# A change to a kernel

A Trainium2 kernel in raw Bass. Each change is traced through the code before it is run; then its result is given, and at the end why.

## The inputs

From the reference program:

~~~python
kernel_name = 'mk_xattn_ffn_d2_seqx_r4_321b9f'
~~~

The reference program's inputs, by name, type and shape:

~~~text
x: float32 [4, 512, 512]
ctx_2048: float32 [4, 64, 512]
mask_BxS2_bk0: bool [4, 64]
L0_ffn_ln1_w: float32 [512]
L0_ffn_ln2_w: float32 [512]
L0_ffn_kv_d_w: float32 [512, 128]
L0_ffn_q_d_w: float32 [512, 128]
L0_ffn_k_u_w: float32 [128, 256]
L0_ffn_v_u_w: float32 [128, 512]
L0_ffn_q_u_w: float32 [128, 256]
L0_ffn_rope_k_w: float32 [512, 256]
L0_ffn_rope_q_w: float32 [128, 256]
L0_ffn_o_w: float32 [512, 512]
L0_ffn_sh_gate: float32 [512, 256]
L0_ffn_sh_up: float32 [512, 256]
L0_ffn_sh_down: float32 [256, 512]
L0_ffn_r_gate: float32 [7, 512, 256]
L0_ffn_r_up: float32 [7, 512, 256]
L0_ffn_r_down: float32 [7, 256, 512]
L0_ffn_router_w: float32 [512, 7]
L0_ffn_router_b: float32 [7]
L1_ffn_router_w: float32 [32, 512]
L1_ffn_w_gate: float32 [32, 512, 192]
L1_ffn_w_up: float32 [32, 512, 192]
L1_ffn_w_down: float32 [32, 192, 512]
~~~

## The kernel

This version passes the check below. Parts that the changes do not touch are left out, as marked.

~~~python
# ... lines 1 to 7 stand in the diff
TOKENS = BATCH * SEQ
TILES = TOKENS // P
TPB = SEQ // P
DC = D // P
KEYS = 64
HEADS, HD = 16, 32
ROT = HD // 2
LAT = 128
EPS = 1e-5
SPARE = P
BLOCKS = TOKENS // P
RING = 4
# ... lines 20 to 25 stand in the diff
                  ("cos", TPB * ROT), ("sin", TPB * ROT // 2), ("expert", 32), ("offset0", 8),
                  ("offset1", 32), ("token", TILES), ("tile", 2)]:
    CONST[_name] = (_at, _at + _n)
    _at += _n
CONST_COLS = _at
class Moe:
    def __init__(self, name, experts, routed, top, inner, scaling):
# ... lines 33 to 37 left out
        self.tiles = -(-most // GROUP) * GROUP
# ... lines 39 to 42 left out
        self.cols = DC * self.up + len(self.fc) * D
MOE0 = Moe("moe0", 8, 7, 2, 256, 8.0)
MOE1 = Moe("moe1", 32, 32, 8, 192, 1.0)
class Steps:
    def __init__(self, eng, sem, base=0, passed=None):
        self.eng, self.sem, self.base, self.passed, self.n = eng, sem, base, passed, 0
    def did(self, ins):
        ins.then_inc(self.sem, 1)
        self.n += 1
    def wait(self):
        self.eng.wait_ge(self.sem, self.base + self.n)
    def hold(self):
        hold(self.eng, self.sem, self.base + self.n, self.passed)
    def run(self, ins):
        self.did(ins)
        self.wait()
# ... lines 59 to 66 left out
def build(nc, a, out, stop=None, debug=None):
    ctx = ExitStack()
    def sb(name, shape, dt=F32):
        return ctx.enter_context(nc.sbuf_tensor(name, shape, dt))
    def sem(name):
        return ctx.enter_context(nc.semaphore(name))
    with ctx:
# ... lines 74 to 77 left out
            "psum": ctx.enter_context(nc.psum_tensor("psum", [P, 8, 512], F32)),
# ... lines 79 to 83 left out
        for moe in (MOE0, MOE1):
            n = moe.name
            dram[n] = {
                "rows": nc.dram_tensor(f"{n}_rows", (TOKENS + SPARE, D), F32, kind="Internal").ap(),
                "sum": nc.dram_tensor(f"{n}_sum", (TOKENS + SPARE, D), F32, kind="Internal").ap(),
                "slots": nc.dram_tensor(f"{n}_slots", (moe.blocks * P, 2), F32, kind="Internal").ap(),
# ... lines 90 to 107 left out
def dump(nc, debug, d, before, moe):
    with nc.semaphore("dumped") as s, nc.Block() as block:
        @block.sync
        def _(sp):
            sp.dma_start(debug[0], d["rows"]).then_inc(s, 16)
            sp.dma_start(debug[1], d["sum"]).then_inc(s, 16)
# ... lines 114 to 119 left out
        "prob": sb(f"{moe.name}_prob", [P, TPB, max(n, 8)]), "logit": sb(f"{moe.name}_logit", [P, TPB, n]),
# ... lines 121 to 127 left out
def choose(nc, steps, r, moe, c, token, before, masked):
# ... lines 129 to 138 left out
    steps.wait()
    steps.did(v.tensor_copy(r["chosen"][:, :, :], r["index"][:, :, 0:k]))
    steps.did(v.reciprocal(r["total"][:, :, :], r["total"][:, :, :]))
    steps.wait()
# ... lines 143 to 149 left out
    for t in range(TPB):
        ins = v.tensor_tensor(before[:, t + 1, :], before[:, t, :], r["mask"][:, t, :], ALU.add)
        if t < TPB - 1:
            steps.run(ins)
    ins.then_inc(masked, 1)
# ... lines 155 to 158 left out
        nc.tensor.matmul(o, c["earlier"], r["mask"][:, t, :], start=True, stop=False)
        last = nc.tensor.matmul(o, m["ones"][:, :], before[:, t, :], start=False, stop=True)
    return last
def slots(nc, steps, r, moe, c, m, before, bank, offset):
# ... lines 163 to 166 left out
    steps.wait()
# ... lines 168 to 171 left out
    steps.wait()
# ... lines 173 to 178 left out
def front(nc, a, m, c, dram, s_init):
    ctx = ExitStack()
    with ctx:
        def sb(name, shape, dt=F32):
            return ctx.enter_context(nc.sbuf_tensor(name, shape, dt))
        def sem(name):
            return ctx.enter_context(nc.semaphore(name))
        ps, x, ctx_sb = m["psum"], m["x"], m["ctx"]
        GH = P // HD
        w_kvd, w_qd = sb("w_kvd", [P, DC, LAT]), sb("w_qd", [P, DC, LAT])
        w_kr = sb("w_kr", [P, DC, D // 2])
        w_q = sb("w_q", [LAT, D])
        w_ku, w_vu = sb("w_ku", [LAT, D // 2]), sb("w_vu", [LAT, D])
        w_o = sb("w_o", [P, DC, D])
        w_rt = sb("w_rt", [P, DC, MOE0.routed])
        bias_rt = sb("bias_rt", [P, MOE0.routed])
        ln1, ln2 = sb("ln1", [P, D]), sb("ln2", [P, D])
        ctx_heads = sb("ctx_heads", [P, BATCH, DC, GH * KEYS])
# ... lines 197 to 203 stand in the diff
        y, z = sb("y", [P, TPB, D]), sb("z", [P, TPB, D])
        z_t = sb("z_t", [P, DC, SEQ])
        kv_d, q_d = sb("kv_d", [LAT, SEQ]), sb("q_d", [LAT, SEQ])
        v_sb = sb("v_sb", [P, TPB, D])
        qk = sb("qk", [P, 2, 2 * HEADS, HD])
        rot_a, rot_b = sb("rot_a", [P, 2 * HEADS, ROT]), sb("rot_b", [P, 2 * HEADS, ROT])
        q_t, k_t = sb("q_t", [P, DC, SEQ]), sb("k_t", [P, DC, SEQ])
        neg_top = sb("neg_top", [P, 2, 2])
# ... lines 212 to 224 stand in the diff
        block = ctx.enter_context(nc.Block())
        @block.sync
        def _(sp):
            sp.dma_start(m["const"][:, :], a["const"]).then_inc(S["const"], 16)
            for half in range(2):
                sp.dma_start(ctx_sb[half * KEYS:(half + 1) * KEYS, :, :],
# ... lines 231 to 249 left out
            with sp.Fori(0, BATCH) as b:
                sp.wait_ge(S["hn"], TPB * (b + 1))
                sp.dma_start(r0["sum"][bass.ds(b * SEQ, SEQ), :].rearrange("(t p) d -> p t d", p=P), acc[:, :, :]).then_inc(S["rows_out"], 16)
                sp.dma_start(r0["rows"][bass.ds(b * SEQ, SEQ), :].rearrange("(t p) d -> p t d", p=P), hn[:, :, :]).then_inc(S["rows_out"], 16)
                hold(sp, S["rows_out"], 32 * (b + 1), m["passed"]["sp"])
        @block.gpsimd
        def _(pool):
# ... lines 257 to 263 left out
            g.memset(r["prob"][:, :, :], -1.0).then_inc(S["ones_set"], 1)
            pool.wait_ge(S["ones_set"], 1)
            pool.wait_ge(s_init, 96)
            with pool.Fori(0, BATCH) as b:
                own = Steps(pool, S["pool"], b * 4)
                pool.wait_ge(S["eps0"], b + 1)
                g.tensor_tensor(rstd[:, 0:1], var_e[:, 0:1], m["power"][:, 0:1], ALU.pow).then_inc(S["rstd0"], 1)
                pool.wait_ge(S["var1"], b + 1)
                own.run(g.tensor_tensor(rstd[:, :], var_e[:, :], m["power"][:, 0:TPB], ALU.pow))
                own.run(g.tensor_tensor(rms[:, :], rstd[:, :], rstd[:, :], ALU.mult))
                own.run(g.tensor_tensor(rms[:, :], rms[:, :], mv[:, :, 1], ALU.mult))
                own.run(g.tensor_tensor(rms[:, :], rms[:, :], m["eps"][:, :], ALU.add))
                g.tensor_tensor(rms[:, :], rms[:, :], m["power"][:, 0:TPB], ALU.pow).then_inc(S["rstd1"], 1)
                assert own.n == 4
                pool.wait_ge(S["var2"], b + 1)
                g.tensor_tensor(rms[:, :], var_e[:, :], m["power"][:, 0:TPB], ALU.pow).then_inc(S["rms2"], 1)
# ... lines 280 to 296 stand in the diff
                for j in range(2):
                    sc.activation(att0_t[:, 4 * j:4 * j + 4, :].rearrange("p c q -> p (c q)"), ps[:, 4 + j, :], ACT.Copy).then_inc(S["p0_ts"], 1)
                for t in range(TPB):
                    act.wait_ge(S["zt"], b * TPB + t + 1)
                    sc.activation(z_t[:, :, t * P:(t + 1) * P], ps[:, t, :].rearrange("p (c q) -> p c q", q=P), ACT.Copy).then_inc(S["zts"], 1)
                act.wait_ge(S["kvd"], b + 1)
                sc.activation(kv_d[:, :], ps[:, 4, :], ACT.Copy).then_inc(S["kvds"], 1)
                for t in range(TPB):
                    i = t % 2
                    act.wait_ge(S["pp"], b * TPB + t + 1)
                    if t >= 2:
                        act.wait_ge(S["qkt"], b * TPB + t - 1)
                    sc.activation(qk[:, i, :, 0:ROT], ps[:, 2 * i, :].rearrange("p (h e) -> p h e", e=ROT), ACT.Copy).then_inc(S["qkp"], 1)
                    act.wait_ge(S["pv_"], b * TPB + t + 1)
# ... lines 311 to 335 stand in the diff
                        act.wait_ge(S["logit"], b * TPB + t - 1)
                    sc.activation(hn_t[:, t % 2, :, :].rearrange("p c q -> p (c q)"), ps[:, 4 + t % 2, :], ACT.Copy).then_inc(S["hnts"], 1)
                act.wait_ge(S["lgs"], b + 1)
                sc.activation(r["logit"][:, :, :], r["logit"][:, :, :], ACT.Exp, scale=-1.0).then_inc(S["lge"], 1)
        DVE_STEPS = 115
        @block.vector
        def _(dve):
            v = nc.vector
            dve.wait_ge(S["const"], 48)
            pre = Steps(dve, S["acts"])
# ... lines 346 to 351 stand in the diff
                for b in range(BATCH):
                    last = v.tensor_copy(ctx_pairs[rows, b, :, half * HD:(half + 1) * HD], pairs[rows, b, :, half, :])
            for b in range(BATCH):
                dve.wait_ge(S["ctxt"], b + 1)
                for g in range(GH):
                    rows = slice(g * HD, (g + 1) * HD)
                    v.tensor_copy(ctx_heads[rows, b, :, g * KEYS:(g + 1) * KEYS],
                                  ps[rows, b, 0:DC * KEYS].rearrange("p (c k) -> p c k", k=KEYS))
# ... lines 360 to 363 left out
            with dve.Fori(0, BATCH) as b:
                own = Steps(dve, S["dve"], b * DVE_STEPS, m["passed"]["dve"])
                def stats_of(src, t):
                    own.did(v.bn_stats(stats[:, t, :], src))
                    own.hold()
                    own.did(v.bn_aggr(mv[:, t, :], stats[:, t, :]))
                xq = tile_at(x, b * TPB + TPB - 1)
                stats_of(xq, 0)
# ... lines 372 to 378 stand in the diff
                    own.did(v.tensor_tensor(xt, xt, ps[:, 3, :], ALU.add))
                dve.wait_ge(S["s0"], b + 1)
                s2 = ps[:, 1:3, :].rearrange("p a (h k) -> p (a h) k", k=KEYS)
                own.run(v.scalar_tensor_tensor(att0[:, :, :], s2, HD ** -0.5, c["allowed"].unsqueeze(1).to_broadcast([P, HEADS, KEYS]), ALU.mult, ALU.mult))
                own.run(v.tensor_tensor(att0[:, :, :], att0[:, :, :], c["barred"].unsqueeze(1).to_broadcast([P, HEADS, KEYS]), ALU.add))
                own.run(v.tensor_reduce(top0[:, :], att0[:, :, :], AX.X, ALU.max))
                v.tensor_tensor(att0[:, :, :], att0[:, :, :], top0[:, :].unsqueeze(2).to_broadcast([P, HEADS, KEYS]), ALU.subtract).then_inc(S["shift0"], 1)
                dve.wait_ge(S["e0"], b + 1)
                own.run(v.tensor_reduce(sum0[:, :], att0[:, :, :], AX.X, ALU.add))
                own.run(v.reciprocal(sum0[:, :], sum0[:, :]))
                v.tensor_tensor(att0[:, :, :], att0[:, :, :], sum0[:, :].unsqueeze(2).to_broadcast([P, HEADS, KEYS]), ALU.mult).then_inc(S["p0"], 1)
# ... lines 390 to 394 left out
                own.wait()
                v.tensor_scalar(var_e[:, :], mv[:, :, 1], EPS, None, ALU.add).then_inc(S["var1"], 1)
                dve.wait_ge(S["rstd1"], b + 1)
                for t in range(TPB):
                    own.run(v.tensor_scalar(y[:, t, :], tile_at(x, b * TPB + t), mv[:, t, 0:1], rstd[:, t:t + 1], ALU.subtract, ALU.mult))
                    v.scalar_tensor_tensor(z[:, t, :], y[:, t, :], rms[:, t:t + 1], ln1[:, :], ALU.mult, ALU.mult).then_inc(S["z"], 1)
                dve.wait_ge(S["qd"], b + 1)
                v.tensor_copy(q_d[:, :], ps[:, 5, :]).then_inc(S["qds"], 1)
                for t in range(TPB):
# ... lines 404 to 406 left out
                    cos = c["cos"][:, t * ROT:(t + 1) * ROT].unsqueeze(1).to_broadcast([P, 2 * HEADS, ROT])
                    sin = c["sin"][:, t * ROT // 2:(t + 1) * ROT // 2].unsqueeze(1).to_broadcast([P, 2 * HEADS, ROT // 2])
                    own.did(v.tensor_tensor(rot_a[:, :, :], src, cos, ALU.mult))
                    own.did(v.tensor_tensor(rot_b[:, :, 0:ROT // 2], src[:, :, ROT // 2:ROT], sin, ALU.mult))
                    own.did(v.tensor_tensor(rot_b[:, :, ROT // 2:ROT], src[:, :, 0:ROT // 2], sin, ALU.mult))
                    own.wait()
                    if t >= 2:
                        dve.wait_ge(S["qkt"], b * TPB + t - 1)
                    own.did(v.tensor_tensor(qk[:, i, :, ROT:ROT + ROT // 2], rot_a[:, :, 0:ROT // 2], rot_b[:, :, 0:ROT // 2], ALU.subtract))
                    v.tensor_tensor(qk[:, i, :, ROT + ROT // 2:HD], rot_a[:, :, ROT // 2:ROT], rot_b[:, :, ROT // 2:ROT], ALU.add).then_inc(S["qkr"], 1)
# ... lines 417 to 450 stand in the diff
                own.run(v.tensor_tensor(var_e[:, :], mv[:, :, 0], mv[:, :, 0], ALU.mult))
                v.scalar_tensor_tensor(var_e[:, :], var_e[:, :], EPS, mv[:, :, 1], ALU.add, ALU.add).then_inc(S["var2"], 1)
                dve.wait_ge(S["rms2"], b + 1)
                for t in range(TPB):
                    v.scalar_tensor_tensor(hn[:, t, :], h[:, t, :], rms[:, t:t + 1], ln2[:, :], ALU.mult, ALU.mult).then_inc(S["hn"], 1)
                dve.wait_ge(S["logit"], b * TPB + TPB)
                n = MOE0.routed
                v.tensor_tensor(r["logit"][:, :, :], ps[:, 6, 0:TPB * 8].rearrange("p (t e) -> p t e", e=8)[:, :, 0:n],
                                bias_rt[:, :].unsqueeze(1).to_broadcast([P, TPB, n]), ALU.add).then_inc(S["lgs"], 1)
                dve.wait_ge(S["lge"], b + 1)
                own.run(v.tensor_scalar(r["logit"][:, :, :], r["logit"][:, :, :], 1.0, None, ALU.add))
# ... lines 462 to 464 left out
                dve.wait_ge(S["ranked"], b + 1)
                slots(nc, own, r, MOE0, c, m, m["before0"], 7, c["offset0"][:, 0:n]).then_inc(S["slotted"], 1)
                dve.wait_ge(S["scattered"], 16 * TPB * MOE0.top * (b + 1))
                dve.wait_ge(S["rows_out"], 32 * (b + 1))
                assert own.n == DVE_STEPS, own.n
        @block.tensor
        def _(pe):
            mm, tr = nc.tensor.matmul, nc.tensor.transpose
            ident = c["ident"]
            pe.wait_ge(S["const"], 48)
            for b in range(BATCH):
                for k in range(DC):
                    last = tr(ps[:, b, k * KEYS:(k + 1) * KEYS], ctx_sb[0:KEYS, b, k * P:(k + 1) * P], ident[0:KEYS, 0:KEYS])
                last.then_inc(S["ctxt"], 1)
            pe.wait_ge(S["ctxts"], BATCH)
            pe.wait_ge(S["ones_set"], 1)
            pe.wait_ge(S["weights"], 16 * 12)
            with pe.Fori(0, BATCH) as b:
                def four(bank, src):
                    for k in range(DC):
                        last = tr(ps[:, bank, k * P:(k + 1) * P], src[:, k * P:(k + 1) * P], ident)
# ... lines 486 to 492 stand in the diff
                              ctx_heads[:, bass.ds(b, 1), k, :].rearrange("p a n -> p (a n)"), start=True, stop=True)
                last.then_inc(S["s0"], 1)
                pe.wait_ge(S["p0"], b + 1)
                flat = att0[:, :, :].rearrange("p h k -> p (h k)")
                for j in range(HEADS // 2):
                    last = tr(ps[:, 4 + j // 4, (j % 4) * P:(j % 4 + 1) * P], flat[:, j * P:(j + 1) * P], ident)
                last.then_inc(S["p0_t"], 1)
                pe.wait_ge(S["p0_ts"], 2 * (b + 1))
                for j in range(HEADS // 2):
# ... lines 502 to 504 left out
                for t in range(TPB):
                    pe.wait_ge(S["z"], b * TPB + t + 1)
                    four(t, z[:, t, :]).then_inc(S["zt"], 1)
# ... lines 508 to 514 left out
                def project(t):
# ... lines 516 to 519 left out
                    mm(ps[:, 2 * i, 256:512], kv_d[:, q], w_ku[:, :], start=True, stop=True).then_inc(S["pp"], 1)
# ... lines 521 to 524 left out
                    mm(ps[:, 6 + i, :], kv_d[:, q], w_vu[:, :], start=True, stop=True).then_inc(S["pv_"], 1)
                project(0)
                for t in range(TPB):
# ... lines 528 to 531 left out
                    if t >= 1:
                        pe.wait_ge(S["qts"], b * TPB + t)
                        pe.wait_ge(S["kts"], b * TPB + t)
                    flat = qk[:, t % 2, :, :].rearrange("p h e -> p (h e)")
                    four(4, flat[:, 0:D])
                    four(5, flat[:, D:2 * D]).then_inc(S["qkt"], 1)
# ... lines 538 to 590 stand in the diff
                    if t >= 2:
                        pe.wait_ge(S["hnts"], b * TPB + t - 1)
                    four(4 + t % 2, hn[:, t, :]).then_inc(S["hnt"], 1)
                    pe.wait_ge(S["hnts"], b * TPB + t + 1)
                    for k in range(DC):
                        last = mm(ps[:, 6, t * 8:t * 8 + MOE0.routed], hn_t[:, t % 2, k, :], w_rt[:, k, :], start=(k == 0), stop=(k == DC - 1))
                    last.then_inc(S["logit"], 1)
                pe.wait_ge(S["masked"], b + 1)
                places(nc, r, MOE0, c, m, m["before0"], 7).then_inc(S["ranked"], 1)
                pe.wait_ge(S["scattered"], 16 * TPB * MOE0.top * (b + 1))
def mixture(nc, a, m, c, d, moe, before, out):
    ctx = ExitStack()
    with ctx:
        def sb(name, shape, dt=F32):
            return ctx.enter_context(nc.sbuf_tensor(f"{moe.name}_{name}", shape, dt))
        def sem(name):
            return ctx.enter_context(nc.semaphore(f"{moe.name}_{name}"))
        ps = m["psum"]
        E, N, G, I = moe.experts, moe.tiles, moe.groups, moe.inner
        full, n_fc = E * BLOCKS, len(moe.fc)
        ident = c["ident"]
# ... lines 612 to 619 left out
        pair_i, pair = sb("pair_i", [P, G], I32), sb("pair", [P, G, 2])
# ... lines 621 to 624 left out
        rows = [sb(f"rows{u}", [P, D]) for u in range(GROUP)]
# ... lines 626 to 632 left out
        S = {n: sem(n) for n in ("counted chain tiled blocks flipped tables listed ready copied rt rts up silu "
                                 "hidden ht hts down res added stored").split()}
# ... lines 635 to 642 left out
        def _(sp):
# ... lines 644 to 670 left out
            if out is not None:
                sp.wait_ge(S["added"], 16 * N)
                sp.dma_start(out.rearrange("b s d -> (b s) d"), d["sum"][0:TOKENS, :]).then_inc(S["stored"], 16)
                sp.wait_ge(S["stored"], 16)
        @block_.gpsimd
        def _(pool):
# ... lines 677 to 682 left out
            def gather(t, u):
# ... lines 684 to 688 left out
                pool.indirect_dma_start(rows[u][:, :], None, d["rows"], bass.IndirectOffsetOnAxis(idx[u][:, :], 0)).then_inc(gathered[u], 16)
            def tiles(g, last):
                for u in range(GROUP):
# ... lines 692 to 697 left out
                    pool.indirect_dma_start(d["sum"], bass.IndirectOffsetOnAxis(idx[u][:, :], 0), res[u % RESULTS][:, :], None,
                                            compute_op=ALU.add).then_inc(S["added"], 16)
# ... lines 700 to 704 left out
        def _(act):
            sc = nc.scalar
            def flip(t, u):
# ... lines 708 to 710 left out
                sc.activation(rows_t[i][:, :, :].rearrange("p c q -> p (c q)"), ps[:, i, :], ACT.Copy).then_inc(S["rts"], 1)
            def silu(t, u):
# ... lines 713 to 715 left out
                sc.activation(gate[i][:, :], ps[:, 2 + i, 0:I], ACT.Silu).then_inc(S["silu"], 1)
            def tiles(g, last):
                for u in range(GROUP):
# ... lines 719 to 725 left out
                    sc.activation(res[u % RESULTS][:, :], ps[:, 5 + i, :], ACT.Copy, scale=weight[:, bass.ds(t, 1)]).then_inc(S["res"], 1)
# ... lines 727 to 732 left out
        def _(dve):
# ... lines 734 to 754 left out
            v.tensor_scalar(block[:, :], block_f[:, :], float(full), None, ALU.add).then_inc(S["blocks"], 1)
            own.wait()
            own.run(v.tensor_scalar(pair_i[:, :], pair_i[:, :], RING - 1, None, ALU.bitwise_and))
            own.did(v.tensor_copy(pair[:, :, 0], pair_i[:, :]))
            v.tensor_copy(pair[:, :, 1], begun[:, :]).then_inc(S["tiled"], 1)
# ... lines 760 to 763 left out
            own.wait()
# ... lines 765 to 775 left out
            def tiles(g, last):
                for u in range(GROUP):
# ... lines 778 to 780 left out
                    v.tensor_tensor(hid[i][:, :], gate[i][:, :], ps[:, 2 + i, I:2 * I], ALU.mult).then_inc(S["hidden"], 1)
# ... lines 782 to 784 left out
        def _(pe):
            mm, tr = nc.tensor.matmul, nc.tensor.transpose
            mm(ps[:, 0, 0:moe.routed], m["ones"][:, :], before[:, TPB, :], start=True, stop=True).then_inc(S["counted"], 1)
# ... lines 788 to 815 left out
            def tiles(g, last):
                at = load(0, g * GROUP, 0, RING - 1)
                for u in range(GROUP):
# ... lines 819 to 837 left out
                    at = at_next
# ... lines 839 to 842 left out
def middle(nc, a, m, c, dram):
    ctx = ExitStack()
    with ctx:
        def sb(name, shape, dt=F32):
            return ctx.enter_context(nc.sbuf_tensor("m_" + name, shape, dt))
        def sem(name):
            return ctx.enter_context(nc.semaphore("m_" + name))
        ps, x, ctx_sb = m["psum"], m["x"], m["ctx"]
# ... lines 851 to 854 left out
        stats, mv, rstd, var_e = sb("stats", [P, TPB, 6]), sb("mv", [P, TPB, 2]), sb("rstd", [P, TPB]), sb("var_e", [P, TPB])
        xn, xn_t = sb("xn", [P, TPB, D]), sb("xn_t", [P, DC, SEQ])
        att, top, den = sb("att", [P, TPB, KEYS]), sb("top", [P, TPB]), sb("den", [P, TPB])
        att_t = sb("att_t", [KEYS, TPB, P])
        x3, hn, hn_t = sb("x3", [P, TPB, D]), sb("hn", [P, TPB, D]), sb("hn_t", [P, 2, DC, P])
# ... lines 860 to 863 left out
        S = {n: sem(n) for n in names}
# ... lines 865 to 867 left out
        def _(sp):
            sp.dma_start(mask_u8[:, :, :].rearrange("p b k -> p (b k)"), a["mask_BxS2_bk0"].rearrange("b k -> (b k)").partition_broadcast(P)).then_inc(S["mask"], 16)
            for b in range(BATCH):
                sp.dma_start(x[:, b * TPB:(b + 1) * TPB, :], r0["sum"][b * SEQ:(b + 1) * SEQ, :].rearrange("(t p) d -> p t d", p=P)).then_inc(S["x_in"], 16)
            sp.dma_start(w_rt[:, :, :], a["L1_router_t"].rearrange("(c p) n -> p c n", p=P)).then_inc(S["w"], 16)
            with sp.Fori(0, BATCH) as b:
                sp.wait_ge(S["x3"], TPB * (b + 1))
                sp.dma_start(r1["sum"][bass.ds(b * SEQ, SEQ), :].rearrange("(t p) d -> p t d", p=P), x3[:, :, :]).then_inc(S["rows_out"], 16)
                sp.wait_ge(S["hn"], TPB * (b + 1))
                sp.dma_start(r1["rows"][bass.ds(b * SEQ, SEQ), :].rearrange("(t p) d -> p t d", p=P), hn[:, :, :]).then_inc(S["rows_out"], 16)
                hold(sp, S["rows_out"], 32 * (b + 1), m["passed"]["sp"])
        @block.gpsimd
        def _(pool):
            g = nc.gpsimd
            with pool.Fori(0, BATCH) as b:
                pool.wait_ge(S["var"], b + 1)
                g.tensor_tensor(rstd[:, :], var_e[:, :], m["power"][:, 0:TPB], ALU.pow).then_inc(S["rstd"], 1)
                pool.wait_ge(S["var2"], b + 1)
                g.tensor_tensor(rstd[:, :], var_e[:, :], m["power"][:, 0:TPB], ALU.pow).then_inc(S["rstd2"], 1)
                hold(pool, S["slotted"], b + 1, m["passed"]["pool"])
                scatter(pool, r, MOE1, r1["slots"], S["scattered"])
                pool.wait_ge(S["scattered"], 16 * TPB * MOE1.top * (b + 1))
        @block.scalar
        def _(act):
            sc = nc.scalar
            with act.Fori(0, BATCH) as b:
                for t in range(TPB):
                    act.wait_ge(S["xt"], b * TPB + t + 1)
                    sc.activation(xn_t[:, :, t * P:(t + 1) * P], ps[:, t, :].rearrange("p (c q) -> p c q", q=P), ACT.Copy).then_inc(S["xts"], 1)
                act.wait_ge(S["shift"], b + 1)
                sc.activation(att[:, :, :], att[:, :, :], ACT.Exp).then_inc(S["e"], 1)
                act.wait_ge(S["pt"], b + 1)
                sc.activation(att_t[:, :, :].rearrange("p t q -> p (t q)"), ps[0:KEYS, 5, :], ACT.Copy).then_inc(S["pts"], 1)
                for t in range(TPB):
                    act.wait_ge(S["hnt"], b * TPB + t + 1)
                    if t >= 2:
                        act.wait_ge(S["logit"], b * TPB + t - 1)
                    sc.activation(hn_t[:, t % 2, :, :].rearrange("p c q -> p (c q)"), ps[:, t % 2, :], ACT.Copy).then_inc(S["hnts"], 1)
                act.wait_ge(S["lsh"], b + 1)
                sc.activation(r["logit"][:, :, :], r["logit"][:, :, :], ACT.Exp).then_inc(S["le"], 1)
        DVE_STEPS = 51
        @block.vector
        def _(dve):
            v = nc.vector
            pre = Steps(dve, S["masked"])
# ... lines 913 to 916 left out
            pre.wait()
            dve.wait_ge(S["x_in"], 16 * BATCH)
            with dve.Fori(0, BATCH) as b:
# ... lines 920 to 926 left out
                own.wait()
                v.tensor_scalar(var_e[:, :], mv[:, :, 1], EPS, None, ALU.add).then_inc(S["var"], 1)
                dve.wait_ge(S["rstd"], b + 1)
                for t in range(TPB):
                    v.tensor_scalar(xn[:, t, :], tile_at(x, b * TPB + t), mv[:, t, 0:1], rstd[:, t:t + 1], ALU.subtract, ALU.mult).then_inc(S["xn"], 1)
# ... lines 932 to 936 left out
                v.tensor_tensor(att[:, :, :], att[:, :, :], top[:, :].unsqueeze(2).to_broadcast([P, TPB, KEYS]), ALU.subtract).then_inc(S["shift"], 1)
# ... lines 938 to 941 left out
                v.tensor_tensor(att[:, :, :], att[:, :, :], den[:, :].unsqueeze(2).to_broadcast([P, TPB, KEYS]), ALU.mult).then_inc(S["p"], 1)
                for t in range(TPB):
                    dve.wait_ge(S["o"], b * TPB + t + 1)
                    v.tensor_tensor(x3[:, t, :], tile_at(x, b * TPB + t), ps[:, 6 + t % 2, :], ALU.add).then_inc(S["x3"], 1)
                    hold(dve, S["x3"], b * TPB + t + 1, m["passed"]["dve"])
                    stats_of(x3[:, t, :], t)
                own.wait()
                v.tensor_scalar(var_e[:, :], mv[:, :, 1], EPS, None, ALU.add).then_inc(S["var2"], 1)
                dve.wait_ge(S["rstd2"], b + 1)
                for t in range(TPB):
                    v.tensor_scalar(hn[:, t, :], x3[:, t, :], mv[:, t, 0:1], rstd[:, t:t + 1], ALU.subtract, ALU.mult).then_inc(S["hn"], 1)
                dve.wait_ge(S["logit"], TPB * (b + 1))
                lg = ps[:, 2, 0:TPB * N].rearrange("p (t e) -> p t e", e=N)
                own.run(v.tensor_reduce(top_l[:, :], lg, AX.X, ALU.max))
                v.tensor_tensor(r["logit"][:, :, :], lg, top_l[:, :].unsqueeze(2).to_broadcast([P, TPB, N]), ALU.subtract).then_inc(S["lsh"], 1)
                dve.wait_ge(S["le"], b + 1)
                own.run(v.tensor_reduce(sum_l[:, :], r["logit"][:, :, :], AX.X, ALU.add))
                own.run(v.reciprocal(sum_l[:, :], sum_l[:, :]))
                own.run(v.tensor_tensor(r["prob"][:, :, :], r["logit"][:, :, :], sum_l[:, :].unsqueeze(2).to_broadcast([P, TPB, N]), ALU.mult))
                token = c["token"][:, bass.ds(b * TPB, TPB)]
                choose(nc, own, r, MOE1, c, token, m["before1"], S["masked"])
                dve.wait_ge(S["ranked"], b + 1)
                slots(nc, own, r, MOE1, c, m, m["before1"], 3, c["offset1"]).then_inc(S["slotted"], 1)
                dve.wait_ge(S["scattered"], 16 * TPB * MOE1.top * (b + 1))
                dve.wait_ge(S["rows_out"], 32 * (b + 1))
                assert own.n == DVE_STEPS, own.n
        @block.tensor
        def _(pe):
            mm, tr = nc.tensor.matmul, nc.tensor.transpose
            ident = c["ident"]
            pe.wait_ge(S["w"], 16)
            with pe.Fori(0, BATCH) as b:
                def four(bank, src):
                    for k in range(DC):
                        last = tr(ps[:, bank, k * P:(k + 1) * P], src[:, k * P:(k + 1) * P], ident)
                    return last
                for t in range(TPB):
                    pe.wait_ge(S["xn"], b * TPB + t + 1)
                    four(t, xn[:, t, :]).then_inc(S["xt"], 1)
# ... lines 981 to 989 left out
                last.then_inc(S["pt"], 1)
                hold(pe, S["pts"], b + 1, m["passed"]["pe"])
                for t in range(TPB):
                    if t >= 2:
                        hold(pe, S["x3"], b * TPB + t - 1, m["passed"]["pe"])
                    mm(ps[:, 6 + t % 2, :], att_t[:, t, :], tile_at(ctx_sb, b)[0:KEYS, :], start=True, stop=True).then_inc(S["o"], 1)
                for t in range(TPB):
                    pe.wait_ge(S["hn"], b * TPB + t + 1)
                    if t >= 2:
                        pe.wait_ge(S["hnts"], b * TPB + t - 1)
                    four(t % 2, hn[:, t, :]).then_inc(S["hnt"], 1)
                    pe.wait_ge(S["hnts"], b * TPB + t + 1)
                    for k in range(DC):
                        last = mm(ps[:, 2, t * N:(t + 1) * N], hn_t[:, t % 2, k, :], w_rt[:, k, :], start=(k == 0), stop=(k == DC - 1))
                    last.then_inc(S["logit"], 1)
                pe.wait_ge(S["masked"], 3 + b + 1)
# ... lines 1006 to 1014 left out
    row, col = np.arange(P)[:, None], np.arange(P)[None, :]
# ... lines 1016 to 1051 left out
~~~

## The check

Each version is built for the chip and then run in the instruction-level simulator with its race detector on. The run must end, and the outputs must be finite and agree with the reference within bounds. A version can fail by a data race, a semaphore race, a deadlock, NaN or inf, wrong values, a read of memory that it has not written, or a refusal by the build. The simulator fills memory that was never written with NaN and refuses most reads of bytes that still belong to an earlier tile.

## Change 1, to the kernel above

~~~diff
--- before.py
+++ after.py
@@ -1,7 +1,7 @@
 from contextlib import ExitStack
 import concourse.bass as bass
 from concourse import mybir
-F32, I32, U32, U8 = mybir.dt.float32, mybir.dt.int32, mybir.dt.uint32, mybir.dt.uint8
+F32, BF16, I32, U32, U8 = mybir.dt.float32, mybir.dt.bfloat16, mybir.dt.int32, mybir.dt.uint32, mybir.dt.uint8
 ALU, ACT, AX = mybir.AluOpType, mybir.ActivationFunctionType, mybir.AxisListType
 P = 128
 BATCH, SEQ, D = 4, 512, 512
@@ -20,6 +20,15 @@
 GROUP = 8
 RESULTS = 4
 AHEAD = 4
+QUERY_ORDER = (3, 0, 2, 1)
+STEPS = [(i, hp) for pair in (QUERY_ORDER[0:2], QUERY_ORDER[2:4]) for hp in range(HEADS // 2) for i in pair]
+NS = len(STEPS)
+def score_places(ps, s):
+    if s % 2 == 0:
+        return ps[:, 0:2, :]
+    return ps[:, 2, :].rearrange("p (e k) -> p e k", e=2)
+def wide_steps(s):
+    return sum(i >= 2 for i, _ in STEPS[:s])
 CONST = {}
 _at = 0
 for _name, _n in [("ident", P), ("earlier", P), ("future", P), ("allowed", KEYS), ("barred", KEYS),
@@ -197,7 +206,6 @@
         ctx_pairs = sb("ctx_pairs", [P, BATCH, HEADS // 2, 2 * HD])
         stats, mv, rstd = sb("stats", [P, TPB, 6]), sb("mv", [P, TPB, 2]), sb("rstd", [P, TPB])
         rms, var_e = sb("rms", [P, TPB]), sb("var_e", [P, TPB])
-        xn, xn_t = sb("xn", [P, D]), sb("xn_t", [P, DC, P])
         att0 = sb("att0", [P, HEADS, KEYS])
         top0, sum0 = sb("top0", [P, HEADS]), sb("sum0", [P, HEADS])
         att0_t = sb("att0_t", [P, HEADS // 2, P])
@@ -212,13 +220,15 @@
         prob = sb("prob", [P, 2, 2, SEQ])
         prob_t = sb("prob_t", [P, 2, 2 * TPB, P])
         den = sb("den", [P, TPB, HEADS])
-        att, att_t = sb("att", [P, TPB, D]), sb("att_t", [P, 2, DC, P])
+        over_den, att_t = sb("over_den", [P, HEADS, HD]), sb("att_t", [P, TPB, DC, P])
+        ident16, future16 = sb("ident16", [P, P], BF16), sb("future16", [P, P], BF16)
         h, acc, hn = v_sb, y, z
+        xn, xn_t = z[:, 0, :], att_t[:, 0]
         hn_t = sb("hn_t", [P, 2, DC, P])
         r = route_memory(sb, MOE0)
         names = ("const x weights ones_set eps0 rstd0 xn0 xn0_t xn0_ts s0 mean0 shift0 e0 p0 p0_t p0_ts o0 var1 "
                  "rstd1 z zt zts kvd qd kvds qds pp pr pv_ qkp qkr vs qkt qts kts st ntop pexp pt pta ptb pv "
-                 "attd hres at ats oproj var2 rms2 hn hnt hnts logit lgs lge masked ranked slotted scattered rows_out "
+                 "rden rdt attd hres oproj var2 rms2 hn hnt hnts logit lgs lge masked ranked slotted scattered rows_out "
                  "dve pool ctxt ctxts acts blocks_set").split()
         S = {n: sem("f_" + n) for n in names}
         r0 = dram["moe0"]
@@ -280,17 +290,18 @@
                 hold(pool, S["slotted"], b + 1, m["passed"]["pool"])
                 scatter(pool, r, MOE0, r0["slots"], S["scattered"])
                 pool.wait_ge(S["scattered"], 16 * TPB * MOE0.top * (b + 1))
-        def prob_t_second(act, sc, b, s, ns):
-            act.wait_ge(S["pt"], b * ns + s + 1)
-            act.wait_ge(S["pv"], b * ns + s - 1)
-            w = (s // (HEADS // 2) + 1) * 2 * P - 512
+        def prob_t_second(act, sc, b, s):
+            act.wait_ge(S["pt"], b * NS + s + 1)
+            if s >= 2:
+                act.wait_ge(S["pv"], b * NS + s - 1)
+            w = (STEPS[s][0] + 1) * 2 * P - 512
             sc.activation(prob_t[:, s % 2, 4:4 + w // P, :].rearrange("p c q -> p (c q)"), ps[:, 5, 0:w], ACT.Copy).then_inc(S["ptb"], 1)
         @block.scalar
         def _(act):
             sc = nc.scalar
             with act.Fori(0, BATCH) as b:
                 act.wait_ge(S["xn0_t"], b + 1)
-                sc.activation(xn_t[:, :, :].rearrange("p c q -> p (c q)"), ps[:, 0, :], ACT.Copy).then_inc(S["xn0_ts"], 1)
+                sc.activation(xn_t.rearrange("p c q -> p (c q)"), ps[:, 0, :], ACT.Copy).then_inc(S["xn0_ts"], 1)
                 act.wait_ge(S["shift0"], b + 1)
                 sc.activation(att0[:, :, :], att0[:, :, :], ACT.Exp).then_inc(S["e0"], 1)
                 act.wait_ge(S["p0_t"], b + 1)
@@ -311,25 +322,19 @@
                     sc.activation(v_sb[:, t, :], ps[:, 6 + i, :], ACT.Copy).then_inc(S["vs"], 1)
                     act.wait_ge(S["qkt"], b * TPB + t + 1)
                     sc.activation(q_t[:, :, t * P:(t + 1) * P], ps[:, 4, :].rearrange("p (c q) -> p c q", q=P), ACT.Copy).then_inc(S["qts"], 1)
-                NS = TPB * HEADS // 2
-                for s in range(NS):
-                    i, hp = s // (HEADS // 2), s % (HEADS // 2)
+                for s, (i, hp) in enumerate(STEPS):
                     n, u = (i + 1) * P, s % 2
                     act.wait_ge(S["ntop"], b * NS + s + 1)
                     if s >= 2:
                         act.wait_ge(S["pt"], b * NS + s - 1)
                     for e in range(2):
-                        ins = sc.activation(prob[:, u, e, 0:n], ps[:, 2 * u + e, 0:n], ACT.Exp, bias=neg_top[:, u, e:e + 1],
+                        ins = sc.activation(prob[:, u, e, 0:n], score_places(ps, s)[:, e, 0:n], ACT.Exp, bias=neg_top[:, u, e:e + 1],
                                             scale=HD ** -0.5, accum_out=den[:, i, 2 * hp + e:2 * hp + e + 1])
                     ins.then_inc(S["pexp"], 1)
-                    if s >= 1 and (s - 1) // (HEADS // 2) >= 2:
-                        prob_t_second(act, sc, b, s - 1, NS)
-                prob_t_second(act, sc, b, NS - 1, NS)
-                for t in range(TPB):
-                    act.wait_ge(S["at"], b * TPB + t + 1)
-                    if t >= 2:
-                        act.wait_ge(S["oproj"], b * TPB + t - 1)
-                    sc.activation(att_t[:, t % 2, :, :].rearrange("p c q -> p (c q)"), ps[:, t % 2, :], ACT.Copy).then_inc(S["ats"], 1)
+                    if s >= 1 and STEPS[s - 1][0] >= 2:
+                        prob_t_second(act, sc, b, s - 1)
+                if STEPS[NS - 1][0] >= 2:
+                    prob_t_second(act, sc, b, NS - 1)
                 for t in range(TPB):
                     act.wait_ge(S["hnt"], b * TPB + t + 1)
                     if t >= 2:
@@ -346,6 +351,8 @@
             pre.did(v.memset(ctx_heads[:, :, :, :], 0.0))
             pre.did(v.memset(ctx_pairs[:, :, :, :], 0.0))
             pre.wait()
+            v.tensor_copy(ident16[:, :], c["ident"])
+            v.tensor_copy(future16[:, :], c["future"])
             pairs = ctx_sb[:, :, :].rearrange("p b (j two e) -> p b j two e", two=2, e=HD)
             for half in range(2):
                 rows = slice(half * KEYS, (half + 1) * KEYS)
@@ -372,7 +379,7 @@
                 own.wait()
                 v.tensor_scalar(var_e[:, 0:1], mv[:, 0, 1:2], EPS, None, ALU.add).then_inc(S["eps0"], 1)
                 dve.wait_ge(S["rstd0"], b + 1)
-                v.tensor_scalar(xn[:, :], xq, mv[:, 0, 0:1], rstd[:, 0:1], ALU.subtract, ALU.mult).then_inc(S["xn0"], 1)
+                v.tensor_scalar(xn, xq, mv[:, 0, 0:1], rstd[:, 0:1], ALU.subtract, ALU.mult).then_inc(S["xn0"], 1)
                 dve.wait_ge(S["mean0"], b + 1)
                 for t in range(TPB - 1):
                     xt = tile_at(x, b * TPB + t)
@@ -417,34 +424,42 @@
                     dve.wait_ge(S["qkt"], b * TPB + t + 1)
                     dve.wait_ge(S["qkr"], b * TPB + t + 1)
                     v.tensor_copy(k_t[:, :, t * P:(t + 1) * P], ps[:, 5, :].rearrange("p (c q) -> p c q", q=P)).then_inc(S["kts"], 1)
-                NS = TPB * HEADS // 2
-                for s in range(NS + 1):
+                def denominators(i, s):
+                    dve.wait_ge(S["pexp"], b * NS + s + 1)
+                    if QUERY_ORDER[0] != i:
+                        dve.wait_ge(S["rdt"], b * TPB + QUERY_ORDER.index(i))
+                    v.reciprocal(over_den[:, :, :], den[:, i, :].unsqueeze(2).to_broadcast([P, HEADS, HD])).then_inc(S["rden"], 1)
+                def attended(i, s):
+                    dve.wait_ge(S["rdt"], b * TPB + QUERY_ORDER.index(i) + 1)
+                    own.did(v.tensor_copy(att_t[:, i].rearrange("p c q -> p (c q)"), ps[:, 3, :]))
+                    dve.wait_ge(S["pv"], b * NS + s + 1)
+                    own.wait()
+                    v.tensor_tensor(att_t[:, i].rearrange("p c q -> p (c q)"), ps[:, 6 + i % 2, :],
+                                    att_t[:, i].rearrange("p c q -> p (c q)"), ALU.mult).then_inc(S["attd"], 1)
+                for s in range(NS + 2):
                     if s < NS:
-                        i, u = s // (HEADS // 2), s % 2
+                        i, u = STEPS[s][0], s % 2
                         n = (i + 1) * P
                         dve.wait_ge(S["st"], b * NS + s + 1)
                         if s >= 2:
                             dve.wait_ge(S["pexp"], b * NS + s - 1)
-                        own.run(v.tensor_reduce(neg_top[:, u, :], ps[:, 2 * u:2 * u + 2, 0:n], AX.X, ALU.max))
+                        own.run(v.tensor_reduce(neg_top[:, u, :], score_places(ps, s)[:, :, 0:n], AX.X, ALU.max))
                         v.tensor_scalar(neg_top[:, u, :], neg_top[:, u, :], -(HD ** -0.5), None, ALU.mult).then_inc(S["ntop"], 1)
-                    if s >= 1:
+                    if 1 <= s <= NS:
                         q = s - 1
-                        w = min(512, (q // (HEADS // 2) + 1) * 2 * P)
+                        w = min(512, (STEPS[q][0] + 1) * 2 * P)
                         dve.wait_ge(S["pt"], b * NS + q + 1)
                         if q >= 2:
                             dve.wait_ge(S["pv"], b * NS + q - 1)
                         v.tensor_copy(prob_t[:, q % 2, 0:w // P, :].rearrange("p c q -> p (c q)"), ps[:, 4, 0:w]).then_inc(S["pta"], 1)
-                        if (q + 1) % (HEADS // 2) == 0:
-                            i = q // (HEADS // 2)
-                            dve.wait_ge(S["pexp"], b * NS + q + 1)
-                            own.run(v.reciprocal(den[:, i, :], den[:, i, :]))
-                            dve.wait_ge(S["pv"], b * NS + q + 1)
-                            v.tensor_tensor(att[:, i, :].rearrange("p (h e) -> p h e", e=HD), ps[:, 6 + i % 2, :].rearrange("p (h e) -> p h e", e=HD),
-                                            den[:, i, :].unsqueeze(2).to_broadcast([P, HEADS, HD]), ALU.mult).then_inc(S["attd"], 1)
-                for t in range(TPB):
-                    dve.wait_ge(S["oproj"], b * TPB + t + 1)
-                    v.tensor_tensor(h[:, t, :], y[:, t, :], ps[:, 2 + t % 2, :], ALU.add).then_inc(S["hres"], 1)
-                    dve.wait_ge(S["hres"], b * TPB + t + 1)
+                    if s >= 2 and STEPS[s - 2][1] == HEADS // 2 - 1:
+                        attended(STEPS[s - 2][0], s - 2)
+                    if 1 <= s <= NS and STEPS[s - 1][1] == HEADS // 2 - 1:
+                        denominators(STEPS[s - 1][0], s - 1)
+                for n, t in enumerate(QUERY_ORDER):
+                    dve.wait_ge(S["oproj"], b * TPB + n + 1)
+                    v.tensor_tensor(h[:, t, :], y[:, t, :], ps[:, n, :], ALU.add).then_inc(S["hres"], 1)
+                    dve.wait_ge(S["hres"], b * TPB + n + 1)
                     own.did(v.tensor_tensor(acc[:, t, :], tile_at(x, b * TPB + t), h[:, t, :], ALU.add))
                     stats_of(h[:, t, :], t)
                 own.wait()
@@ -486,7 +501,7 @@
                     return last
                 mm(ps[:, 3, :], m["mean_w"][:, :], tile_at(ctx_sb, b)[0:KEYS, :], start=True, stop=True).then_inc(S["mean0"], 1)
                 pe.wait_ge(S["xn0"], b + 1)
-                four(0, xn[:, :]).then_inc(S["xn0_t"], 1)
+                four(0, xn).then_inc(S["xn0_t"], 1)
                 pe.wait_ge(S["xn0_ts"], b + 1)
                 for k in range(DC):
                     last = mm(ps[:, 1 + k // 2, (k % 2) * 256:(k % 2) * 256 + 256], xn_t[:, k, :],
@@ -538,53 +553,56 @@
                 pe.wait_ge(S["qts"], TPB * (b + 1))
                 pe.wait_ge(S["kts"], TPB * (b + 1))
                 pe.wait_ge(S["vs"], TPB * (b + 1))
-                NS = TPB * HEADS // 2
                 def scores(s):
-                    i, hp, u = s // (HEADS // 2), s % (HEADS // 2), s % 2
+                    (i, hp), to = STEPS[s], score_places(ps, s)
                     n = (i + 1) * P
                     if s >= 2:
                         pe.wait_ge(S["pexp"], b * NS + s - 1)
                     for e in range(2):
                         k, g = (2 * hp + e) // GH, (2 * hp + e) % GH
                         rows = slice(g * HD, (g + 1) * HD)
-                        mm(ps[:, 2 * u + e, 0:n], q_t[rows, k, i * P:(i + 1) * P], k_t[rows, k, 0:n], start=True, stop=False)
-                        last = mm(ps[:, 2 * u + e, n - P:n], ident, c["future"], start=False, stop=True)
+                        mm(to[:, e, 0:n], q_t[rows, k, i * P:(i + 1) * P], k_t[rows, k, 0:n], start=True, stop=False)
+                        last = mm(to[:, e, n - P:n], ident16[:, :], future16[:, :], start=False, stop=True)
                     last.then_inc(S["st"], 1)
+                def attend(s):
+                    (i, hp), u = STEPS[s], s % 2
+                    pe.wait_ge(S["pta"], b * NS + s + 1)
+                    if i >= 2:
+                        pe.wait_ge(S["ptb"], b * wide_steps(NS) + wide_steps(s + 1))
+                    if hp == 0 and QUERY_ORDER.index(i) >= 2:
+                        pe.wait_ge(S["attd"], b * TPB + (2 if i % 2 == QUERY_ORDER[1] % 2 else 1))
+                    for j in range(i + 1):
+                        for e in range(2):
+                            k, g = (2 * hp + e) // GH, (2 * hp + e) % GH
+                            cols = slice((2 * hp + e) * HD, (2 * hp + e + 1) * HD)
+                            last = mm(ps[g * HD:(g + 1) * HD, 6 + i % 2, k * P:(k + 1) * P], v_sb[:, j, cols],
+                                      prob_t[:, u, 2 * j + e, :], start=(j == 0), stop=(j == i))
+                    last.then_inc(S["pv"], 1)
+                def denominators(i):
+                    n = QUERY_ORDER.index(i)
+                    pe.wait_ge(S["rden"], b * TPB + n + 1)
+                    if n >= 1:
+                        pe.wait_ge(S["attd"], b * TPB + n)
+                    four(3, over_den[:, :, :].rearrange("p h e -> p (h e)")).then_inc(S["rdt"], 1)
                 scores(0)
-                for s in range(NS):
-                    i, hp, u = s // (HEADS // 2), s % (HEADS // 2), s % 2
+                for s in range(NS + 2):
                     if s + 1 < NS:
                         scores(s + 1)
-                    pe.wait_ge(S["pexp"], b * NS + s + 1)
-                    if s >= 1:
-                        pe.wait_ge(S["pta"], b * NS + s)
-                        if (s - 1) // (HEADS // 2) >= 2:
-                            pe.wait_ge(S["ptb"], b * (NS // 2) + s - NS // 2)
-                    for j in range(i + 1):
-                        for e in range(2):
-                            q = 2 * j + e
-                            last = tr(ps[:, 4 + q // 4, (q % 4) * P:(q % 4 + 1) * P], prob[:, u, e, j * P:(j + 1) * P], ident)
-                    last.then_inc(S["pt"], 1)
-                    pe.wait_ge(S["pta"], b * NS + s + 1)
-                    if i >= 2:
-                        pe.wait_ge(S["ptb"], b * (NS // 2) + s + 1 - NS // 2)
-                        if hp == 0:
-                            pe.wait_ge(S["attd"], b * TPB + i - 1)
-                    for e in range(2):
-                        cols = slice((2 * hp + e) * HD, (2 * hp + e + 1) * HD)
-                        for j in range(i + 1):
-                            last = mm(ps[:, 6 + i % 2, cols], prob_t[:, u, 2 * j + e, :], v_sb[:, j, cols], start=(j == 0), stop=(j == i))
-                    last.then_inc(S["pv"], 1)
-                for t in range(TPB):
-                    pe.wait_ge(S["attd"], b * TPB + t + 1)
-                    if t >= 2:
-                        pe.wait_ge(S["oproj"], b * TPB + t - 1)
-                    four(t % 2, att[:, t, :]).then_inc(S["at"], 1)
-                    pe.wait_ge(S["ats"], b * TPB + t + 1)
-                    if t >= 2:
-                        pe.wait_ge(S["hres"], b * TPB + t - 1)
+                    if 1 <= s <= NS:
+                        attend(s - 1)
+                    if s >= 2 and STEPS[s - 2][1] == HEADS // 2 - 1:
+                        denominators(STEPS[s - 2][0])
+                    if s < NS:
+                        pe.wait_ge(S["pexp"], b * NS + s + 1)
+                        for j in range(STEPS[s][0] + 1):
+                            for e in range(2):
+                                q = 2 * j + e
+                                last = tr(ps[:, 4 + q // 4, (q % 4) * P:(q % 4 + 1) * P], prob[:, s % 2, e, j * P:(j + 1) * P], ident)
+                        last.then_inc(S["pt"], 1)
+                for n, t in enumerate(QUERY_ORDER):
+                    pe.wait_ge(S["attd"], b * TPB + n + 1)
                     for k in range(DC):
-                        last = mm(ps[:, 2 + t % 2, :], att_t[:, t % 2, k, :], w_o[:, k, :], start=(k == 0), stop=(k == DC - 1))
+                        last = mm(ps[:, n, :], att_t[:, t, k, :], w_o[:, k, :], start=(k == 0), stop=(k == DC - 1))
                     last.then_inc(S["oproj"], 1)
                 for t in range(TPB):
                     pe.wait_ge(S["hn"], b * TPB + t + 1)
~~~

### Trace

1. Hunks in order, without judgement.
 - BF16 is imported. `QUERY_ORDER`, `STEPS`, `NS`, `score_places` (banks 0-1 on even steps, halves of bank 2 on odd steps) and `wide_steps` are added.
 - Own buffers `xn` and `xn_t` go. They become `z[:, 0, :]` and `att_t[:, 0]`.
 - `att` goes. `over_den`, a four-slot `att_t`, `ident16` and `future16` come.
 - Semaphores `at` and `ats` go; `rden` and `rdt` come.
 - ACT: `prob_t_second` follows STEPS with a guard on `pv`, exp reads `score_places`, and the `att_t` copies are removed.
 - DVE: bf16 copies in the prologue, new helpers `denominators` and `attended`, a loop to NS + 2, and residuals in QUERY_ORDER from banks 0-3.
 - PE: `scores` with the bf16 mask, `attend` writing transposed output by 32-partition column tiles, `denominators` into bank 3, and output projection in QUERY_ORDER.

2. STEPS by hand. HEADS // 2 = 8, so NS = 32. Pair (3, 0) gives s = 0..15: s=0 is (3,0), s=1 is (0,0), s=14 is (3,7), s=15 is (0,7). Pair (2, 1) gives s=16 = (2,0), s=17 = (1,0), s=30 = (2,7), s=31 = (1,7). Odd steps have i of 0 or 1, so n is at most 256. Each half of bank 2 holds 256 fp32, so the widths fit exactly.

3. Space and step count. Per partition, 2 KiB + 2 KiB + 8 KiB go (xn, xn_t, att), `att_t` grows from 4 to 8 KiB, `over_den` adds 2 KiB and the bf16 pair adds 0.5 KiB. The net is a drop of 5.5 KiB. For DVE_STEPS = 115, the old loop had 32 reduces plus 4 reciprocals through `own`. The new loop has 32 reduces plus 4 `own.did` copies. The count stays 36 and the assert holds.

4. Does the bf16 mask matmul mix badly with the fp32 group? Both of its operands are bf16 in SBUF and its destination is the fp32 PSUM bank, which TensorE writes. `ident16` and `future16` are copied by DVE ahead of the `ctx_pairs` and `ctx_heads` copies, and PE executes `pe.wait_ge(S["ctxts"], BATCH)` before the loop. The increment lines are in the omitted part. Nothing printed refuses it.

5. Accumulation flags. On odd steps both heads share bank 2, but the e=0 group ends with its mask matmul before e=1 starts, so a clearing start hits a finished group. In `attend`, e=0 and e=1 are open together, but at g and g+1, which are different quadrants. The Trainium skill's PSUM page has the zero region as bank × written quadrants, so they are independent. The next hp with the same g uses another k column range after the earlier group is complete.

6. Layout. `v_sb[:, j, cols]` is stationary with 32 columns and `prob_t` is moving, so the output is [32 features, 128 queries] at partitions 32g, columns kP. Transposing `over_den` in four chunks gives row g*32+e, chunk k, with head 4k+g. Both match, and `att_t[:, i, k, :]` is then a correct stationary operand for `w_o[:, k, :]`.

7. First trips, b = 0. PE issues scores(0); at s=0 it issues scores(1), waits pexp ≥ 1, transposes, and pt = 1. At s=1, scores(2) waits pexp ≥ 1; attend(0) waits pta ≥ 1 and ptb ≥ 0 + wide_steps(1) = 1. DVE at s=1 reduces step 1 (st ≥ 2 is met), then sends pta 1. ACT runs exp(1) and then `prob_t_second(0)`, whose `pv` wait is skipped, so ptb = 1. The first trips move on.

8. Are banks 4 and 5 free before each transpose? attend(s-1) waits pta ≥ s, and ptb when that step is wide, before the transposes of s. After a narrow step, bank 5 was released through attend(s-2). That closes it.

9. Middle trip: s = 15 and 16, the end of the first pair.
 - DVE s=15 ends with denominators(3, 14): pexp ≥ 15, then rden = 1.
 - PE s=16: scores(17) with pexp ≥ 16; attend(15) with pta ≥ 16, hp = 7, so no `attd` wait; denominators(3): rden ≥ 1, n = 0, so rdt = 1; then pexp ≥ 17 and the transposes, giving pt = 17.
 - DVE s=16: reduce(16), pta = 16, attended(3, 14): rdt ≥ 1, pv ≥ 15, attd = 1. Then denominators(0, 15): pexp ≥ 16, rdt ≥ 1, rden = 2.

10. Trip s = 17. PE issues scores(18) (pexp ≥ 17 is reached), then attend(16). Step 16 is (2, 0), so hp == 0 and `QUERY_ORDER.index(2)` is 2. The line is `pe.wait_ge(S["attd"], b * TPB + (2 if i % 2 == QUERY_ORDER[1] % 2 else 1))`. Here 2 % 2 = 0 and QUERY_ORDER[1] % 2 = 0, so PE waits attd ≥ 2.

11. Who raises attd to 2? Only the `attended` helper does, and its second call is attended(0, 15) at DVE s=17. It starts with `dve.wait_ge(S["rdt"], b * TPB + QUERY_ORDER.index(i) + 1)`, which is rdt ≥ 2. Who raises rdt to 2? Only PE's denominators(0), run when STEPS[s - 2] = STEPS[15], at PE s=17. In the printed body `attend(s - 1)` stands before `denominators(STEPS[s - 2][0])`, so this increment sits behind the blocked wait in PE's own stream.

12. Can another increment or an earlier call break the ring? PE's denominators at s=16 covered only STEPS[14], giving rdt = 1. No other printed line raises `rdt` or `attd`. DVE's copy for attended(0) is itself gated on rdt, so its multiply cannot go first. The ring is PE: attd ≥ 2, DVE: rdt ≥ 2, with PE's own increment after its wait. It does not depend on timing.

13. Remaining places. attend(17), query 1, would wait only attd ≥ 1 for bank 7, used by query 3; that is satisfiable. For the end of the loop, denominators(2) at PE s=32 needs rden ≥ 3 and attd ≥ 2, and denominators(1) at s=33 needs attd ≥ 3; neither has a later attend(hp=0) ahead of it, so those trips would close. In the projection, banks 0-2 are past their exps. Bank 3 is query 1's, after attd ≥ 4, so its copy is done.

14. Aliases. `xn` in `z[:, 0, :]` is consumed by PE before DVE writes z, by way of `xn0_t`, ACT and `s0`. The previous batch's z, as `hn`, is stored before DVE passes `rows_out`. `xn_t` in `att_t[:, 0]` is read by the s0 matmuls long before attended(0). No race appears ahead of s = 17.

15. Weighing. The build has no visible reason to refuse, and no unordered access was found before the first batch's step 17. There the bank 6 reuse wait in attend(16) needs the result of a transpose that PE issues only afterwards. It is certain on every schedule, in batch 0, so the forecast is that the run stops with PE and DVE waiting on each other.

Verdict before the run: it deadlocks (chance of passing: 3 in 100).

### Result

The version failed with a data race.

~~~text
PsumBankConflict: PSUM bank conflict (core 0): PE WRITE(psum) and the earlier PE WRITE(psum) both use PSUM bank 2, partitions 0-31, and nothing orders them: the earlier instruction is PE instruction #134 and engine PE is only synchronized with PE instructions through #129. PSUM collision: two Tensor Engine matmuls from different row tiles (stationary operands at SBUF partitions 0 and 32, tiling mode 32x128) write the same PSUM bank quadrant (partitions 0-127 and 0-127) without ordering. The PE array runs different row tiles of one tiling mode concurrently; on trn2 this is NRT error 1004 (PSUM_COLLISION) at 4 or more fp32 columns per matmul and silently wrong sums at 1-2 columns.
Prior Instruction I-1546 :  PE Matmult out=[dt.float32@psum_set+1024:[[4096, 128], [1, 128]]] in=[dt.float32@k_t_set:[[2048, 32], [1, 128]], dt.float32@q_t_set:[[2048, 32], [1, 128]]] start_tensor_calc=True stop_tensor_calc=False tile_size=(32, 128) tile_position=(0, 0) 
Current Instruction I-1548 :  PE Matmult out=[dt.float32@psum_set+1280:[[4096, 128], [1, 128]]] in=[dt.float32@k_t_set+65536:[[2048, 32], [1, 128]], dt.float32@q_t_set+65536:[[2048, 32], [1, 128]]] start_tensor_calc=True stop_tensor_calc=False tile_size=(32, 128) tile_position=(32, 0) 
~~~

## Trying a fix

I-1546 and I-1548 are the score matmuls of heads 0 and 1 in `scores(1)`. Their stationary `q_t` rows start at partitions 0 and 32, yet `score_places` puts both in bank 2, at bytes 1024 and 1280 of it counted in words. Before the change, `2 * u + e` gave each head its own bank. Finished accumulation groups do not order row tiles. Banks 3 to 7 have other duties, so a semaphore between the odd step's heads is a small cure; even steps keep two banks. Steps 10 to 12 of the trace also hold: `attend(16)` waits for `attd` 2, which needs the `rdt` that PE issues after it. Calling `denominators` before `attend` mends that ring.

~~~diff
--- before.py
+++ after.py
@@ -229,5 +229,5 @@
         names = ("const x weights ones_set eps0 rstd0 xn0 xn0_t xn0_ts s0 mean0 shift0 e0 p0 p0_t p0_ts o0 var1 "
                  "rstd1 z zt zts kvd qd kvds qds pp pr pv_ qkp qkr vs qkt qts kts st ntop pexp pt pta ptb pv "
-                 "rden rdt attd hres oproj var2 rms2 hn hnt hnts logit lgs lge masked ranked slotted scattered rows_out "
+                 "head0 rden rdt attd hres oproj var2 rms2 hn hnt hnts logit lgs lge masked ranked slotted scattered rows_out "
                  "dve pool ctxt ctxts acts blocks_set").split()
         S = {n: sem("f_" + n) for n in names}
@@ -564,4 +564,7 @@
                         mm(to[:, e, 0:n], q_t[rows, k, i * P:(i + 1) * P], k_t[rows, k, 0:n], start=True, stop=False)
                         last = mm(to[:, e, n - P:n], ident16[:, :], future16[:, :], start=False, stop=True)
+                        if s % 2 == 1 and e == 0:
+                            last.then_inc(S["head0"], 1)
+                            pe.wait_ge(S["head0"], b * (NS // 2) + s // 2 + 1)
                     last.then_inc(S["st"], 1)
                 def attend(s):
@@ -589,8 +592,8 @@
                     if s + 1 < NS:
                         scores(s + 1)
+                    if s >= 2 and STEPS[s - 2][1] == HEADS // 2 - 1:
+                        denominators(STEPS[s - 2][0])
                     if 1 <= s <= NS:
                         attend(s - 1)
-                    if s >= 2 and STEPS[s - 2][1] == HEADS // 2 - 1:
-                        denominators(STEPS[s - 2][0])
                     if s < NS:
                         pe.wait_ge(S["pexp"], b * NS + s + 1)
~~~

The mask matmul of head 0 raises `head0` 16 times a batch, and PE waits for it before head 1, so the row tiles are ordered. At s=17, `denominators(0)` needs `rden` 2 and `attd` 1, both raised by DVE at s=16; `rdt` 2 then frees `attd` 2 for `attend(16)`. The trips at 32 and 33 close too. One added semaphore is small. The risk left is an unseen fault in the column-tiled products or the bf16 mask. Chance of passing: 80 in 100.

The patched version passed the check.

The run ended with the race and the predicted ring both absent; neither edit was tested alone, and the patched version was not run on a chip. The wait cures the collision: on the 16 odd steps a batch PE issues head 1's score matmul only after head 0's mask matmul is complete. The scores still use three banks. "bytes 1024 and 1280 of it counted in words" is wrong: these are fp32 element offsets from the start of PSUM, so 0 and 256 within bank 2.

## Why change 1 failed

The rule comes from the message and the Trainium skill's PSUM page: different row tiles of one tiling mode must not write one bank × quadrant without ordering, even in disjoint columns. Before the change each head had its own bank, and `pe.wait_ge(S["pexp"], b * NS + s - 1)` held its reuse.

Whether a chip would be harmed too is open. Whether the 128-row mask matmul between the two keeps them apart on silicon is not run.

The trace in hindsight. Step 5 went wrong: "On odd steps both heads share bank 2" was closed because the e=0 group ends before e=1 starts. It tested only the has_written bits and did not ask whether the two matmuls come from different row tiles. `rows` with HD = 32 would have shown that at s=1, before any run. Step 7's "The first trips move on" holds for the semaphore counts only, since the run stopped at `scores(1)`. Step 14's "No race appears ahead of s = 17" is false for the same reason, and so is step 15's forecast, which took the deadlock for the first fault of the run.

Steps 10 to 12 stand on recount. That deadlock is in the failing code but was not run there, since the race comes first. In the patched version `denominators(STEPS[s - 2][0])` stands before `attend(s - 1)`; its `attd` wait asks only for 1 at s=17, which `attended(3, 14)` has raised, and the run ended. The counts in steps 2, 3 and 13 hold.

To carry over. When a change packs outputs of matmuls with fewer than 128 contraction rows into one PSUM bank, compare the start partitions of their stationary operands: different row tiles of one tiling mode that write the same bank × quadrant need separate banks, a wait or an explicit drain, however disjoint their columns and however complete their accumulation groups.
